# Edge-sort and aggregation one-hots: pair-interleaved layout, a smaller comparison table, and both payload words built on ScalarE

A Trainium2 kernel in raw Bass, reviewed for correctness before it was run.

## The reference

~~~python
import numpy as np
import jax
import jax.numpy as jnp
def _softmax(x, axis=-1):
    return jax.nn.softmax(x, axis=axis)
def _gelu(x):
    return jax.nn.gelu(x, approximate=True)
def _silu(x):
    return jax.nn.silu(x)
def _sigmoid(x):
    return jax.nn.sigmoid(x)
def _layernorm(x, axis=-1, eps=1e-05):
    m = jnp.mean(x, axis=axis, keepdims=True)
    v = jnp.var(x, axis=axis, keepdims=True)
    return (x - m) / jnp.sqrt(v + eps)
def _scatter_add(tgt, idx, src, axis=0):
    return tgt.at[idx].add(src)
def _segment_sum(src, seg, n):
    return jax.ops.segment_sum(src, seg, n)
kernel_name = 'mk_gnn_ffn_d1_gnn_r32_45f451'
def setup_inputs(seed: int=0):
    np.random.seed(seed)
    _w = jnp.asarray
    def _rec_inputs():
        import jax
        import jax.numpy as jnp
        _gk = jax.random.key(seed)
        x = -0.0002117 + 1 * jax.random.normal(jax.random.fold_in(_gk, 1), (3125, 256), jnp.float32)
        src = jax.random.randint(jax.random.fold_in(_gk, 2), (50000,), 0, 3125, jnp.int32)
        dst = jax.random.randint(jax.random.fold_in(_gk, 3), (50000,), 0, 3125, jnp.int32)
        _o = jnp.argsort(dst, stable=True)
        src = src[_o]
        dst = dst[_o]
        edge_weight = jax.random.uniform(jax.random.fold_in(_gk, 12), (50000,), jnp.float32, 0.0, 1)
        return (x, src, dst, edge_weight)
    x, src, dst, edge_weight = _rec_inputs()
    def _L0_gnn_setup():
        import jax, jax.numpy as jnp
        import numpy as np
        N_NODES = 3125
        N_EDGES = 100000
        DIM_IN = 256
        DIM_OUT = 256
        key = jax.random.key(seed)
        ks = jax.random.split(key, 8)
        feat_in = jax.random.normal(ks[0], (N_NODES, DIM_IN), dtype=jnp.float32)
        edge_row = jax.random.randint(ks[1], (N_EDGES,), 0, N_NODES, dtype=jnp.int32)
        edge_col = jax.random.randint(ks[2], (N_EDGES,), 0, N_NODES, dtype=jnp.int32)
        edge_val = jax.random.uniform(ks[3], (N_EDGES,), dtype=jnp.float32)
        s1 = 1.0 / np.sqrt(DIM_IN)
        s2 = 1.0 / np.sqrt(DIM_OUT)
        W1 = jax.random.normal(ks[4], (DIM_IN, DIM_OUT), dtype=jnp.float32) * s1
        b1 = jnp.zeros((DIM_OUT,), dtype=jnp.float32)
        W2 = jax.random.normal(ks[5], (DIM_OUT, DIM_OUT), dtype=jnp.float32) * s2
        b2 = jnp.zeros((DIM_OUT,), dtype=jnp.float32)
        eps = jnp.zeros((1,), dtype=jnp.float32)
        offset = jnp.zeros((DIM_OUT,), dtype=jnp.float32)
        scale = jnp.ones((DIM_OUT,), dtype=jnp.float32)
        return {'feat_in': feat_in, 'edge_row': edge_row, 'edge_col': edge_col, 'edge_val': edge_val, 'W1': W1, 'b1': b1, 'W2': W2, 'b2': b2, 'eps': eps, 'offset': offset, 'scale': scale}
    _L0_gnn_all = _L0_gnn_setup()
    _L0_gnn_in = {k: v for k, v in _L0_gnn_all.items() if k in ('W1', 'b1', 'W2', 'b2', 'eps', 'offset', 'scale')}
    del _L0_gnn_all
    def _L0_ffn_setup():
        import jax, jax.numpy as jnp
        import numpy as np
        TOP_K = 2
        LN_EPS = 1e-05
        key = jax.random.key(seed)
        ks = jax.random.split(key, 8)
        B, S, D, E, H = (16, 1024, 256, 8, 1024)
        x = jax.random.normal(ks[0], (B, S, D), dtype=jnp.float32)
        Wr = jax.random.normal(ks[1], (D, E), dtype=jnp.float32) * 0.1
        br = jnp.zeros((E,), dtype=jnp.float32)
        ln_g = jnp.ones((E, D), dtype=jnp.float32)
        ln_b = jnp.zeros((E, D), dtype=jnp.float32)
        W1 = jax.random.normal(ks[2], (E, D, H), dtype=jnp.float32) * (1.0 / np.sqrt(D))
        b1 = jnp.zeros((E, H), dtype=jnp.float32)
        W2 = jax.random.normal(ks[3], (E, H, D), dtype=jnp.float32) * (1.0 / np.sqrt(H))
        b2 = jnp.zeros((E, D), dtype=jnp.float32)
        return {'x': x, 'Wr': Wr, 'br': br, 'ln_g': ln_g, 'ln_b': ln_b, 'W1': W1, 'b1': b1, 'W2': W2, 'b2': b2}
    _L0_ffn_all = _L0_ffn_setup()
    _L0_ffn_in = {k: v for k, v in _L0_ffn_all.items() if k in ('Wr', 'br', 'ln_g', 'ln_b', 'W1', 'b1', 'W2', 'b2')}
    del _L0_ffn_all
    return {'x': x, 'src': src, 'dst': dst, 'edge_weight': edge_weight, 'L0_gnn_W1': _L0_gnn_in['W1'], 'L0_gnn_b1': _L0_gnn_in['b1'], 'L0_gnn_W2': _L0_gnn_in['W2'], 'L0_gnn_b2': _L0_gnn_in['b2'], 'L0_gnn_eps': _L0_gnn_in['eps'], 'L0_gnn_offset': _L0_gnn_in['offset'], 'L0_gnn_scale': _L0_gnn_in['scale'], 'L0_ffn_Wr': _L0_ffn_in['Wr'], 'L0_ffn_br': _L0_ffn_in['br'], 'L0_ffn_ln_g': _L0_ffn_in['ln_g'], 'L0_ffn_ln_b': _L0_ffn_in['ln_b'], 'L0_ffn_W1': _L0_ffn_in['W1'], 'L0_ffn_b1': _L0_ffn_in['b1'], 'L0_ffn_W2': _L0_ffn_in['W2'], 'L0_ffn_b2': _L0_ffn_in['b2']}
def reference(x, src, dst, edge_weight, L0_gnn_W1, L0_gnn_b1, L0_gnn_W2, L0_gnn_b2, L0_gnn_eps, L0_gnn_offset, L0_gnn_scale, L0_ffn_Wr, L0_ffn_br, L0_ffn_ln_g, L0_ffn_ln_b, L0_ffn_W1, L0_ffn_b1, L0_ffn_W2, L0_ffn_b2):
    import jax
    import jax.numpy as jnp
    def _L0_gnn_ref(feat_in, edge_row, edge_col, edge_val, W1, b1, W2, b2, eps, offset, scale):
        import jax, jax.numpy as jnp
        import numpy as np
        N_NODES = 3125
        N_EDGES = 100000
        DIM_IN = 256
        DIM_OUT = 256
        msg = edge_val[:, None] * feat_in[edge_col]
        aggr = jax.ops.segment_sum(msg, edge_row, num_segments=feat_in.shape[0])
        aggr = aggr + (1.0 + eps) * feat_in
        h = jnp.maximum(aggr @ W1 + b1, 0.0) @ W2 + b2
        h = jnp.maximum(h, 0.0)
        mean = jnp.mean(h, axis=1, keepdims=True)
        var = jnp.var(h, axis=1, keepdims=True) + 1e-10
        return (h - mean) * scale * jax.lax.rsqrt(var) + offset
    def _L0_ffn_ref(x, Wr, br, ln_g, ln_b, W1, b1, W2, b2):
        import jax, jax.numpy as jnp
        import numpy as np
        TOP_K = 2
        LN_EPS = 1e-05
        B, S, D = x.shape
        N = B * S
        xt = x.reshape(N, D)
        logits = xt @ Wr + br
        probs = jax.nn.softmax(logits, axis=-1)
        top_p, top_idx = jax.lax.top_k(probs, TOP_K)
        weights = top_p / top_p.sum(axis=-1, keepdims=True)
        mu = xt.mean(axis=-1, keepdims=True)
        var = ((xt - mu) ** 2).mean(axis=-1, keepdims=True)
        xn = (xt - mu) * jax.lax.rsqrt(var + LN_EPS)
        xe = xn[None, :, :] * ln_g[:, None, :] + ln_b[:, None, :]
        h = jax.nn.gelu(jnp.einsum('end,edh->enh', xe, W1) + b1[:, None, :], approximate=False)
        y = jnp.einsum('enh,ehd->end', h, W2) + b2[:, None, :]
        y_tok = jnp.transpose(y, (1, 0, 2))
        sel = jnp.take_along_axis(y_tok, top_idx[:, :, None], axis=1)
        out = (weights[:, :, None] * sel).sum(axis=1)
        return out.reshape(B, S, D)
    x = x + _L0_gnn_ref(_layernorm(x, axis=-1), src, dst, edge_weight, L0_gnn_W1, L0_gnn_b1, L0_gnn_W2, L0_gnn_b2, L0_gnn_eps, L0_gnn_offset, L0_gnn_scale)
    x = x + _L0_ffn_ref(_layernorm(x, axis=-1)[None], L0_ffn_Wr, L0_ffn_br, L0_ffn_ln_g, L0_ffn_ln_b, L0_ffn_W1, L0_ffn_b1, L0_ffn_W2, L0_ffn_b2)[0]
    return x
_drawn_inputs = setup_inputs
def setup_inputs(seed=0):
    import zlib
    import numpy as np
    out = dict(_drawn_inputs(seed))
    spreads = {'L0_gnn_b1': (0.0, 0.1),
     'L0_gnn_b2': (0.0, 0.1),
     'L0_gnn_offset': (0.0, 0.1),
     'L0_gnn_scale': (1.0, 0.2),
     'L0_ffn_br': (0.0, 0.1),
     'L0_ffn_ln_g': (1.0, 0.2),
     'L0_ffn_ln_b': (0.0, 0.1),
     'L0_ffn_b1': (0.0, 0.1),
     'L0_ffn_b2': (0.0, 0.1)}
    factors = {}
    for name, (base, spread) in spreads.items():
        noise = np.random.default_rng([zlib.crc32(name.encode()), seed]).standard_normal(out[name].shape)
        drawn = base * np.exp(spread * noise) if base else spread * noise
        out[name] = jnp.asarray(drawn.astype(out[name].dtype))
    for name, factor in factors.items():
        out[name] = (out[name] * factor).astype(out[name].dtype)
    return out
~~~

## The kernel before

This version passed the check below.

Parts that the change does not touch are left out, as marked.

~~~python
from contextlib import ExitStack
import numpy as np
import concourse.bass as bass
from concourse import mybir
ALU = mybir.AluOpType
ACT = mybir.ActivationFunctionType
AX_X = mybir.AxisListType.X
F32 = mybir.dt.float32
F16 = mybir.dt.float16
BF16 = mybir.dt.bfloat16
I32 = mybir.dt.int32
U32 = mybir.dt.uint32
P = 128
def moe_gnn_program(nc, x, src, dst, edge_weight, gW1, gb1, gW2, gb2, geps, goffset, gscale,
                    Wr, br, ln_g, ln_b, W1, b1, W2, b2, sum_d):
    N, D = x.shape
    E = src.shape[0]
    NE, _, H = W1.shape
    KC, HC = D // P, H // P
    NT = (N + P - 1) // P
    LAST = N - (NT - 1) * P
    NB = NT
    EC = (E + P - 1) // P
    EFULL = E // P
    EREST = E - EFULL * P
    CH = (80, 104, 104, EC - 288)
    NCH = len(CH)
    HB = 8
    T0 = [sum(CH[:c]) for c in range(NCH)]
    SN = [-(-(C + NB - 1) // HB) * HB for C in CH]
    SB = [sum(SN[:c]) for c in range(NCH)]
    STEPS = sum(SN)
    CMAX = max(CH) + max(CH) % 2
    assert max(SN) <= P and all(t % HB == 0 for t in T0)
    RG = 20
    RING = 32
    LEAD = 2 * HB
    SWB = 3
    LAG = 5
    SR = 2 * HB
    PACK = 4
    KOFF = (NT // 2 + 1) * P
    BIG = float(1 << 20)
    SHIFT = 14
    LOW = 11
    XSCALE = 1024.0
    KTOP = 2
    LN_EPS, GNN_EPS = 1e-5, 1e-10
    RC = KTOP * NT
    FT = (N * KTOP + NE * (P - 1)) // P
    XR = 4
    FT += -FT % XR
    WSCALE = 32.0
    WE = 2 * KC * H
    assert WE == 2 * HC * D
    PREP2 = 3
    LATE = (4, 5, 6, 7, 3)
    G = 5
    assert NT % G == 0
    xl_d = nc.dram_tensor("xl_d", (N, 2 * D), F16, kind="Internal").ap()
    xn_d = nc.dram_tensor("xn_d", (N + P, D), F32, kind="Internal").ap()
    biasrow_d = nc.dram_tensor("biasrow_d", (3, (NE + 1) * D), BF16, kind="Internal").ap()
    with ExitStack() as ctx:
        def sb(name, shape, dt):
            return ctx.enter_context(nc.sbuf_tensor(name, shape, dt))
        def sem(name):
            return ctx.enter_context(nc.semaphore(name))
        bank = [ctx.enter_context(nc.psum_tensor(f"bank{i}", [P, 512], F32)) for i in range(8)]
        Wall = sb("Wall", [P, 2 * NE * WE], F16)
        RA = sb("RA", [P, (NT + 1) * D], F32)
        RB = sb("RB", [P, NT * D], F32)
# ... lines 72 to 80 left out
        x_in = f32view(Wall, w2f, NT * D).rearrange("p (t d) -> p t d", d=D)
        x_parts = f32view(Wall, w2f + NT * D, NT * D).bitcast(F16).rearrange("p (t d) -> p t d", d=2 * D)
        ring = f32view(Wall, 2 * w2f - RING * D, RING * D).bitcast(F16)
        acc = RA[:, :].rearrange("p (t d) -> p t d", d=D)
        h2, xn = acc, acc
        x1 = RB[:, :].rearrange("p (t d) -> p t d", d=D)
        at = w2f + PREP2 * WE // 2
        gw1 = f32view(Wall, at, KC * D).rearrange("p (c n) -> p c n", c=KC)
# ... lines 89 to 91 left out
        gsc_bc, gof_bc = (f32view(Wall, at + k * D, D) for k in range(1, 3))
        assert at + 3 * D <= 2 * w2f - RING * D
        at = 0
        e_oh = []
        for k in range(2):
            e_oh.append(f32view(Wall, at, CMAX * NB // 2).bitcast(F16).rearrange("p (b t) -> p b t", b=NB))
            at += CMAX * NB // 2
        N2 = 32 + NB
        spread_d = []
        for k in range(3):
            spread_d.append(f32view(Wall, at, RG * NB // 2).bitcast(F16)[0:N2, :].rearrange("p (b t) -> p b t", b=NB))
            at += RG * NB // 2
        blk_rep = f32view(Wall, at, RG * NB // 2).bitcast(F16).rearrange("p (b t) -> p b t", b=NB)
        own_rep = f32view(Wall, at + RG * NB // 2, RG * NB // 2).bitcast(F16)[0:N2, :].rearrange("p (b t) -> p b t", b=NB)
        at += RG * NB
        incl, base = (f32view(Wall, at + k * P, P)[0:NB, :] for k in range(2))
        base_i, high_i = (f32view(Wall, at + k * P, P).bitcast(I32)[0:NB, :] for k in range(2, 4))
        at += 4 * P
        base_h = f32view(Wall, at, P // 2).bitcast(F16)[0:N2, :]
        at += P // 2
        unit_h = f32view(Wall, at, P // 2).bitcast(F16)[0:N2, :]
        own_h = f32view(Wall, at + P // 2, P // 2).bitcast(F16)[0:N2, 0:NB]
        at += P
        PAY = 4
        at += at % 2
        pay = [f32view(Wall, at + k * (EC + 1), EC) for k in range(2)]
        pay_h = [w.bitcast(F16).rearrange("p (c two) -> p c two", two=2) for w in pay]
        at += 2 * (EC + 1)
        lane_h, step_h = (f32view(Wall, at + k * (EC + 1) // 2, (EC + 1) // 2).bitcast(F16) for k in range(2))
        at += EC + 1
        lo_hot, hi_hot = (f32view(Wall, at + k * SR * P // 2, SR * P // 2).bitcast(F16)
                          .rearrange("p (s n c) -> p s n c", s=2, c=HB) for k in range(2))
        at += SR * P
        lo_word = f32view(Wall, at, SR * 2 * P).rearrange("p (s k n) -> p s k n", s=SR, k=2)
        at += SR * 2 * P
        pos_f, step_f = (f32view(Wall, at + k * P, P) for k in range(2))
        pos_i, pos_j = (f32view(Wall, at + k * P, P).bitcast(I32) for k in range(2, 4))
        at += 4 * P
        blk_h = f32view(Wall, at, (EC + 1) // 2).bitcast(F16)[:, 0:EC]
        at += (EC + 1) // 2
        blk_i = f32view(Wall, at, EC).bitcast(I32)
        at += EC
        off_zero = f32view(Wall, at, EC)
        at += EC
        w_s = f32view(Wall, at, EC)
        at += EC
        idx_s, idx_t = (f32view(Wall, at + k * P, P) for k in range(2))
        tile_hot = [f32view(Wall, at + k * P, P) for k in range(2, 4)]
        at += 4 * P
        sel = f32view(Wall, at, P).bitcast(F16)[0:NB, :]
        at += P
        after = f32view(Wall, at, P).bitcast(F16)[0:NB, :]
        at += P
        row_t = f32view(Wall, at, P)[0:1, :]
        row_i = f32view(Wall, at + P, P)[0:1, :].bitcast(I32)
        at += 2 * P
        small25 = f32view(Wall, at, 64)[0:NB, :]
        at += 64
        assert at <= w2f
        rank_s, first_n, last_n, pairs_n, some_n, ends_n, starts_n, delta_n, shift_n, down_n = (
            small25[:, k:k + 1] for k in range(10))
        first_i, last_i = (small25[:, k:k + 1].bitcast(I32) for k in range(12, 14))
        down_h, delta_h = (small25[:, k:k + 1].bitcast(F16)[:, 0:1] for k in range(14, 16))
        tile_col = f32view(Wall, at, 1)
        w_max = f32view(Wall, at + 1, 2)
        w_top = f32view(Wall, at + 3, 1)[0:1, :]
        w_exp = f32view(Wall, at + 4, 2).bitcast(I32)
        at += 8
        assert at <= w2f
        rec_all = gbuf[:, :, :].rearrange("p a d -> p (a d)")
        rec_i = rec_all[:, 0:EC].bitcast(I32)
        at = EC + 1
        rec_key, rec_w = (rec_all[:, at + k * STEPS // 2:at + (k + 1) * STEPS // 2].bitcast(F16) for k in range(2))
        rec_r = rec_all[:, at + STEPS:at + 2 * STEPS]
        at += 2 * STEPS
        above_big = rec_all[:, at:at + P // 2].bitcast(BF16)
        assert at + P // 2 <= 8 * D
        SWF = SWB * HB * P
        TABF = STEPS + STEPS // PACK
        REPF = HB * P // 2
        XEARLY = (NT * D - SWF - TABF - REPF) // D
        Sw = RB[:, NT * D - SWF:NT * D].bitcast(F16).rearrange("p (s k n c) -> p s k n c", s=SWB, k=2, c=HB)
        rep = RB[:, NT * D - SWF - TABF - REPF:NT * D - SWF - TABF].bitcast(F16).rearrange("p (n c) -> p n c", c=HB)
        blk_tab, slot_tab = (RB[0:1, NT * D - SWF - lo:NT * D - SWF - hi].bitcast(I32) for lo, hi in ((STEPS, 0), (TABF, STEPS)))
        xs = [RA[:, q * D:(q + 1) * D] for q in range(XR)]
        at = XR * D
        xhi, xlo, hhi, hlo, h32, ysb = [], [], [], [], [], []
        for q in range(2):
            for lst, n in ((xhi, D // 2), (xlo, D // 2), (hhi, H // 2), (hlo, H // 2)):
                lst.append(RA[:, at:at + n].bitcast(F16))
                at += n
            h32.append(RA[:, at:at + H])
            at += H
            ysb.append(RA[:, at:at + D])
            at += D
        assert at <= NT * D
        stages = [stage[:, :], f32view(Wall, (NE - 1) * WE // 2, KC * H)]
        def w2_staged(a, load=0):
            return stages[load % 2][:, a * H:(a + 1) * H].rearrange("p (c d) -> p c d", d=D)
        aggT, h1T, xT = ([rec_all[:, (2 * k + q) * D:(2 * k + q + 1) * D] for q in range(2)] for k in range(3))
        ident = sb("ident", [P, P], F32)
        ones = sb("ones", [P, P], F32)
        above = sb("above", [P, P], F32)
        upto = sb("upto", [32, 32], F32)
        iota_i = RA[:, 0:HB * P].bitcast(I32)
        iota_f = sb("iota_f", [P, P], F32)
        iota_h = sb("iota_h", [P, 256], F16)
        tile_at = sb("tile_at", [P, NT], F32)
        part_i = sb("part_i", [P, 1], F32)
        zero_h = sb("zero_h", [P, 256], F16)
        one_h = sb("one_h", [P, 1], F16)
        one_b = sb("one_b", [3, P], BF16)
        w_scale = sb("w_scale", [P, 1], F32)
        w_back = sb("w_back", [P, 1], F32)
        small = sb("small", [P, 4 * P], F32)
        exp_tab = sb("exp_tab", [1, FT // XR], I32)
        exp_row = sb("exp_row", [1, FT + XR + FT // XR], F32)
        biasT = sb("biasT", [P, P], F32)
        b1T = sb("b1T", [P, NE * HC], F32)
        BC = (NE + 1) * D // P
# ... lines 212 to 214 left out
        spare = sb("spare", [P, 1], F32)
        slot_tok = sb("slot_tok", [P, FT], I32)
        slot_gate = sb("slot_gate", [P, FT], F32)
        eps1 = sb("eps1", [P, 1], F32)
# ... lines 219 to 229 left out
        at += 96
        room_i, room_f = small[:, at:at + 33].bitcast(I32), small[:, at + 34:at + 67]
        at += 68
        past = small[0:32, at:at + P].bitcast(F16)
        assert at + P <= 4 * P
        rows_in = stage[:, 0:P]
        e_key, e_idx = (stage[:, (k + 1) * 400:(k + 1) * 400 + EC].bitcast(I32) for k in range(2))
        ew = stage[:, 1200:1200 + EC]
        rt = gbuf[:, :, :].rearrange("p a d -> p (a d)")
        def rslice(k, n):
# ... lines 240 to 256 left out
        SCH = RC // 5
# ... lines 258 to 363 left out
        FULL = (NT - 1) * P
        STORES = 16 * 2 * (NT // G + 1)
# ... lines 366 to 387 left out
        CONV = [(e, k, a) for e in range(NE) for k in range(2 if e < PREP2 else 1) for a in range(2)]
        CONV_LOAD = {}
        for e, k, a in CONV:
            CONV_LOAD.setdefault((e, k), len(CONV_LOAD))
        CONV_AT = {6 + (SN[-1] - 12) // 11 * (j // 2) + 5 * (j % 2): j for j in range(len(CONV))}
# ... lines 393 to 395 left out
        LATE_AT = {2 + 4 * j: j for j in range(2 * (len(LATE) - 1))}
        @block.sync
        def _(sp):
# ... lines 399 to 401 left out
            for a, t in ((src, e_key), (dst, e_idx), (edge_weight, ew)):
                sp.dma_start(t[0:EREST, EFULL:EC], a[EFULL * P:E].rearrange("(p c) -> p c", c=1)).then_inc(edges_in, 16)
            sp.wait_ge(const_done, 2)
            for g in range(NT // G):
# ... lines 406 to 428 left out
            for rows in (xn_d, sum_d):
                for h in range(KC):
                    sp.dma_start(rows[N:N + P, h * P:(h + 1) * P], zrow).then_inc(spare_zeroed, 16)
            sp.wait_ge(xl_stored, 16 * (NT // G + 1))
            sp.wait_ge(acc_set, NT // G)
# ... lines 434 to 463 left out
            for g in range(NT // G):
# ... lines 465 to 467 left out
                for rows, dst_d, ready in ((x1, sum_d, x1_done), (xn, xn_d, norm_out)):
# ... lines 469 to 472 left out
                    sp.dma_start(dst_d[at:at + full * P, :].rearrange("(t p) d -> p t d", p=P),
                                 rows[:, G * g:G * g + full, :]).then_inc(rows_stored, 16)
                    if last:
                        sp.dma_start(dst_d[FULL:N, :], rows[0:LAST, NT - 1, :]).then_inc(rows_stored, 16)
            sp.wait_ge(slot_hi_built, RC // SCH)
            sp.dma_start(b2rows, biasrow_d[:, 0:NE * D]).then_inc(b2_in, 16)
# ... lines 479 to 481 left out
        def _(pool):
            steps = [0]
            def link(ins):
                steps[0] += 1
                ins.then_inc(pool_step, 1)
                pool.wait_ge(pool_step, steps[0])
            pool.memset(e_key[:, EFULL:EC], 0)
            pool.memset(e_idx[:, EFULL:EC], 0)
            link(pool.memset(ew[:, EFULL:EC], 0.0))
            pool.nop().then_inc(const_done, 1)
            link(pool.memset(x_in[:, NT - 1, :], 0.0))
            pool.nop().then_inc(const_done, 1)
            link(pool.iota(iota_i[:, 0:256], [[1, 256]], base=0, channel_multiplier=0))
            link(pool.tensor_copy(iota_h[:, :], iota_i[:, 0:256]))
            pool.memset(one_h[:, :], 1.0)
            pool.memset(ones[:, :], 1.0)
            pool.memset(above[:, :], 1.0)
            pool.memset(upto[:, :], 1.0)
            pool.tensor_copy(iota_f[:, :], iota_i[:, 0:P])
            link(pool.memset(ident[:, :], 0.0))
            pool.affine_select(out=ident[:, :], in_=ident[:, :], compare_op=ALU.not_equal, fill=1.0, base=0,
                               pattern=[[-1, P]], channel_multiplier=1)
            pool.affine_select(out=above[:, :], in_=above[:, :], compare_op=ALU.is_ge, fill=0.0, base=-1,
                               pattern=[[1, P]], channel_multiplier=-1)
            link(pool.affine_select(out=upto[:, :], in_=upto[:, :], compare_op=ALU.is_ge, fill=0.0, base=0,
                                    pattern=[[1, 32]], channel_multiplier=-1))
            link(pool.tensor_scalar(above_big[:, :], ident[:, :], BIG, None, ALU.mult))
            link(pool.tensor_tensor(above_big[:, :], above_big[:, :], above[:, :], ALU.add))
            link(pool.iota(iota_i[:, 0:1], [[1, 1]], base=0, channel_multiplier=1))
            link(pool.tensor_copy(part_i[:, :], iota_i[:, 0:1]))
            link(pool.tensor_scalar(down_n, part_i[0:NB, :], -1.0, float(NB), ALU.mult, ALU.add))
            link(pool.tensor_copy(down_h, down_n))
            pool.memset(zero_h[:, :], 0.0)
            link(pool.memset(rows_in, 0.0))
            pool.nop().then_inc(const_done, 1)
            link(pool.iota(iota_i[:, 0:NT], [[1, NT]], base=0, channel_multiplier=0))
            pool.tensor_scalar(tile_at[:, :], iota_i[:, 0:NT], float(P), None, ALU.mult)
            pool.tensor_scalar(spare[:, :], part_i[:, :], float(N + 1), None, ALU.add)
            link(pool.memset(one_b[:, :], 1.0))
            link(pool.memset(unit_h, 0.0))
            link(pool.memset(unit_h[0:NB, :], 1.0))
            link(pool.memset(unit_h[32:N2, :], float(1 << LOW)))
            link(pool.memset(base_h, 0.0))
            link(pool.memset(own_h, 0.0))
            link(pool.tensor_copy(own_h[0:NB, :], ident[0:NB, 0:NB]))
            link(pool.tensor_copy(own_h[32:N2, :], ident[32:N2, 32:N2]))
            pool.nop().then_inc(const_done, 1)
            link(pool.iota(iota_i[:, 0:HB * P], [[1, P], [0, HB]], base=P, channel_multiplier=0))
            link(pool.tensor_copy(rep, iota_i[:, 0:HB * P].rearrange("p (n c) -> p n c", c=HB)))
            pool.nop().then_inc(const_done, 1)
            link(pool.tensor_copy(own_rep, own_h.rearrange("p (b a) -> p b a", a=1).to_broadcast([N2, NB, RG])))
            link(pool.tensor_copy(blk_rep, iota_h[:, 0:NB].rearrange("p (b a) -> p b a", a=1).to_broadcast([P, NB, RG])))
            pool.nop().then_inc(const_done, 1)
            for t in range(NT):
                pool.wait_ge(hi_rows, t + 1)
                pool.tensor_scalar(x_in[:, t, :], x_in[:, t, :], rstd[:, t:t + 1], nmr[:, t:t + 1], ALU.mult, ALU.add
                                   ).then_inc(xl_rows, 1)
                pool.wait_ge(xl_rows, t + 1)
                pool.tensor_tensor(x_parts[:, t, D:2 * D], x_in[:, t, :], x_parts[:, t, 0:D], ALU.subtract).then_inc(xl_done, 1)
            pool.wait_ge(xl_done, NT)
            pool.wait_ge(eps_ready, 1)
            for g in range(NT // G):
                rows = slice(G * g, G * (g + 1))
                pool.tensor_tensor(acc[:, rows, :], x_in[:, rows, :],
                                   eps1[:, 0:1].rearrange("p (a b) -> p a b", a=1).to_broadcast([P, G, D]), ALU.mult).then_inc(acc_set, 1)
            pool.wait_ge(acc_set, NT // G)
            pool.wait_ge(xl_stored, 16 * (NT // G + 1))
            for c in range(NCH):
                pool.wait_ge(recs_taken, c + 1)
                for t in range(T0[c], T0[c] + CH[c]):
                    if t >= RING:
                        of = max(k for k in range(NCH) if T0[k] <= t - RING)
                        k = t - RING - T0[of]
                        pool.wait_ge(agg_mm, SB[of] + (SN[of] if k == CH[of] - 1 else k + NB))
                    pool.indirect_dma_start(
                        out=ring[:, t % RING * 2 * D:(t % RING + 1) * 2 * D], out_offset=None, in_=xl_d,
# ... lines 558 to 560 left out
            for g in range(NT // G):
                pool.wait_ge(x_early, 16)
                if G * (g + 1) > XEARLY:
                    pool.wait_ge(x_late, 32)
                rows = x1[:, G * g:G * (g + 1), :]
                pool.tensor_tensor(rows, rows, gof_bc.rearrange("p (a d) -> p a d", a=1).to_broadcast([P, G, D]),
                                   ALU.add).then_inc(x_shift, 1)
            for t in range(NT):
# ... lines 569 to 573 left out
            for c in range(0, RC, 2):
                pool.tensor_scalar(slot_lo[:, c, :], iota_f[:, :], pos_lo[:, c:c + 1], None, ALU.is_equal
                                   ).then_inc(slot_lo_built, 1)
            pool.wait_ge(slots_ready, 1)
# ... lines 578 to 596 left out
        def _(pe):
# ... lines 598 to 616 left out
            def row_of_codes(c):
                pe.wait_ge(codes_ready, c + 1)
                mm(ranks[0:1, 192:192 + SN[c]], down_h, sel[:, 0:SN[c]], start=True, stop=True)
                mm(ranks[0:1, 320:320 + SN[c]], delta_h, sel[:, 0:SN[c]], start=True, stop=True)
                mm(ranks[0:SN[c], 450:451], sel[:, 0:SN[c]], delta_h, start=True, stop=True).then_inc(code_row, 1)
            def places(c, k):
                n = sum(groups(j) for j in range(c)) + k
# ... lines 624 to 645 left out
            def sort_step(c, k):
                n, s = T0[c] + k, (T0[c] + k) % SR
                pe.wait_ge(words_built, n + 1)
                if n % HB == 0:
                    pe.wait_ge(sort_built, n // HB + 1)
                if c and k == 0:
                    pe.wait_ge(idx_out, c)
                if k == 0:
                    for j in range(PAY):
                        mm(bank[0][:, j * P:j * P + SN[c]], zero_h[:, 0:P], zero_h[:, 0:SN[c]],
                           start=True, stop=False, skip_group_check=True)
                for j in range(PAY):
                    half = lo_word[:, s, j // 2, :].bitcast(F16).rearrange("p (n two) -> p n two", two=2)[:, :, 1 - j % 2]
                    m = mm(bank[0][:, j * P:j * P + SN[c]], half, hi_hot[:, n // HB % 2, 0:SN[c], n % HB],
                           start=False, stop=k == CH[c] - 1, skip_group_check=True)
                m.then_inc(sort_mm, 1)
            def turn_indices(c):
                pe.wait_ge(idx_out, c + 1)
                nc.tensor.transpose(misc[0:SN[c], 0:P], idx_s[:, 0:SN[c]], ident[:, :]).then_inc(idx_turned, 1)
            def indices_by_tile(c):
                pe.wait_ge(idx_back, c + 1)
                mm(misc[:, P:P + CH[c]], idx_t[0:SN[c], :], tile_hot[c % 2][0:SN[c], 0:CH[c]], start=True, stop=True).then_inc(idx_mm, 1)
            words = {}
            def ring_slot(c, i):
                h, k = divmod(SB[c] + i, PACK)
                if k == 0:
# ... lines 672 to 674 left out
                                                  skip_runtime_bounds_check_because="a word holds PACK slots of the ring")
                return (words[h] // RING ** k) % RING * (2 * D)
            def agg_step(c, i):
                n = SB[c] + i
                at = pe.snap(ring_slot(c, i))
                pe.wait_ge(sw_built, n + 1)
                if n >= 3:
                    pe.wait_ge(agg_added, n - 2)
                if i < CH[c]:
                    t = T0[c] + i
                    pe.wait_ge(gathered[t % RING], 16 * (t // RING + 1))
                o = bank[1 + n % 3][:, 0:D]
                high, low = (Sw[:, n // HB % SWB, k, :, n % HB] for k in range(2))
                mm(o, high, ring[:, bass.ds(at, D)], start=True, stop=False)
                mm(o, low, ring[:, bass.ds(at, D)], start=False, stop=False)
                mm(o, high, ring[:, bass.ds(at + D, D)], start=False, stop=True).then_inc(agg_mm, 1)
            def ln_b_product(j):
                e, k, a = CONV[j]
                load = CONV_LOAD[e, k]
                pe.wait_ge(staged[load % 2], 16 * (load // 2 + 1))
                if j:
                    pe.wait_ge(w_done, j)
                for hc in range(HC // 2):
                    for kc in range(KC):
                        w = kc * H + (HC // 2 * a + hc) * P
# ... lines 700 to 724 left out
            for c in range(NCH):
                k = 0
                for i in range(SN[c]):
                    agg_step(c, i)
                    if c + 1 < NCH:
# ... lines 730 to 825 left out
            def down(t, q, ex):
# ... lines 827 to 830 left out
                for hc in range(HC):
# ... lines 832 to 836 left out
                    if hc == HC - 2:
                        last = hlo[q][:, (HC - 1) * P:HC * P]
                        mm(bank[4 + q][:, 0:D], last, Wall[:, bass.ds(ew2 + (HC - 1) * 2 * D, D)], start=False, stop=False)
                    if hc == 0:
                        mm(bank[4 + q][:, 0:D], one_b[:, :], b2rows[:, bass.ds(eb, D)], start=False, stop=False)
# ... lines 842 to 862 left out
        def _(act):
# ... lines 864 to 867 left out
            def rows_high(lo, hi, nth):
                act.wait_ge(xl_scaled, nth)
                for t in range(lo, hi):
                    act.activation(x_parts[:, t, 0:D], x_in[:, t, :], ACT.Identity, bias=nmr[:, t:t + 1], scale=rstd[:, t:t + 1]
                                   ).then_inc(hi_rows, 1)
            root(1, 0, 2 * G)
            rows_high(0, 2 * G, 1)
            act.wait_ge(eps_in, 16)
            act.wait_ge(scale_ready, 1)
            act.activation(eps1[:, :], eps1[:, :], ACT.Copy, bias=1.0).then_inc(act_step, 1)
            act.wait_ge(act_step, 1)
            act.activation(eps1[:, :], eps1[:, :], ACT.Copy, scale=w_scale[:, 0:1]).then_inc(eps_ready, 1)
            def words(n):
                act.wait_ge(hot_built, n // HB + 1)
                act.activation(lo_word[:, n % SR, 0, :], lo_hot[:, n // HB % 2, :, n % HB], ACT.Copy, scale=pay[0][:, n:n + 1]
                               ).then_inc(words_built, 1)
            def sw_low(n):
                act.wait_ge(sw_hi, n // HB + 1)
                act.activation(Sw[:, n // HB % SWB, 1, :, n % HB], Sw[:, n // HB % SWB, 0, :, n % HB], ACT.Copy,
                               scale=rec_r[:, n:n + 1]).then_inc(sw_built, 1)
            for n in range(CH[0]):
                words(n)
                if n == HB - 1:
                    root(2, 2 * G, NT)
                    rows_high(2 * G, NT, 2)
                if n == SR:
                    act.wait_ge(bias_mm, 1)
                    act.activation(biasT[:, :], bank[7][:, 0:P], ACT.Copy).then_inc(bias_mm, 1)
            for n in range(LEAD):
                sw_low(n)
            for c in range(NCH - 1):
                k = 0
                for i in range(SN[c]):
                    while k < CH[c + 1] and sort_tick(c, k) <= i:
                        words(T0[c + 1] + k)
# ... lines 903 to 905 left out
            def w1_high(e, a, load):
                act.wait_ge(staged[load % 2], 16 * (load // 2 + 1))
                if e == NE - 1:
                    assert load % 2 == 0
                    act.wait_ge(w_done, 2 * load)
                act.activation(Wall[:, e * WE + a * H:e * WE + (a + 1) * H], stages[load % 2][:, a * H:(a + 1) * H], ACT.Copy,
                               scale=biasT[:, 64 + KC * e + a:65 + KC * e + a]).then_inc(w_hi, 1)
            def w2_high(e, a, load):
                act.wait_ge(staged[load % 2], 16 * (load // 2 + 1))
                act.activation(w2_part(e, a, 0), w2_staged(a, load), ACT.Copy, scale=WSCALE).then_inc(w_hi, 1)
            act.wait_ge(g_scaled, 1)
            act.wait_ge(recs_taken, NCH)
            for i in range(SN[-1]):
                if SB[-1] + i + LEAD < STEPS:
                    sw_low(SB[-1] + i + LEAD)
# ... lines 921 to 929 left out
            for n in range(-2, NT + 2 * G + 3):
                t = n + 2
                if 0 <= t < NT:
                    act.wait_ge(t_mm, t + 1)
                    if t >= 2:
                        act.wait_ge(h1_mm, t - 1)
                    act.activation(aggT[t % 2], bank[t % 2][:, 0:D], ACT.Copy, scale=w_back[:, 0:1]).then_inc(t_out, 1)
                t = n - 2 * G - 3
                if 0 <= t < NT:
                    act.wait_ge(r_mm, t + 1)
                    if t >= 2:
                        act.wait_ge(lg_mm, t - 1)
                    act.activation(xT[t % 2], bank[5 + t % 2][:, 0:D], ACT.Copy).then_inc(r_out, 1)
                t = n + 1
                if 0 <= t < NT:
# ... lines 945 to 974 left out
            def x_high(t, q):
                act.wait_ge(ft_mm, 2 + t + 1)
                act.wait_ge(up_mm, 2 * t + 2)
                act.activation(xhi[q], bank[6 + q][:, 0:D], ACT.Copy).then_inc(fx_hi, 1)
            def expert_word(group):
                return act.value_load(exp_tab[0:1, bass.ds(group, 1)], min_val=0, max_val=NE ** (XR + 1) - 1)
# ... lines 981 to 1003 left out
        def _(dve):
# ... lines 1005 to 1018 left out
            def column_hots(c, k):
# ... lines 1020 to 1022 left out
                dve.tensor_tensor(e_oh[c % 2][:, :, cols[0]:cols[-1] + 1], number,
                                  blk_h[:, c0:c0 + n].rearrange("p (a t) -> p a t", a=1).to_broadcast([P, NB, n]),
                                  ALU.is_equal).then_inc(oh_built, 1)
            def totals(c):
                C = CH[c]
# ... lines 1028 to 1030 left out
            def bases(c):
                C = CH[c]
# ... lines 1033 to 1046 left out
            def codes(c):
                C, S = CH[c], SN[c]
# ... lines 1049 to 1063 left out
            def step_table(c):
                C, S = CH[c], SN[c]
# ... lines 1066 to 1172 left out
            link(dve.tensor_copy(w_max[:, 0:1], bank[7][:, 200:201]))
            link(dve.tensor_scalar(w_exp[:, 0:1], w_max[:, 0:1].bitcast(I32), 23, 255, ALU.arith_shift_right, ALU.bitwise_and))
            link(dve.tensor_scalar(w_exp[:, 1:2], w_exp[:, 0:1], -1.0, 268.0, ALU.mult, ALU.add))
            link(dve.tensor_scalar(w_scale[:, :].bitcast(I32), w_exp[:, 1:2], 23, None, ALU.logical_shift_left))
            link(dve.tensor_scalar(w_exp[:, 0:1], w_exp[:, 0:1], -14.0 - 10.0, None, ALU.add))
            link(dve.tensor_scalar(w_back[:, :].bitcast(I32), w_exp[:, 0:1], 23, None, ALU.logical_shift_left))
            dve.nop().then_inc(scale_ready, 1)
            dve.wait_ge(const_done, 4)
# ... lines 1181 to 1196 left out
                if k >= 3:
                    spread(0, k)
                take_places(0, k)
            lanes(0)
            def scaled_coefficients(nth, lo, hi):
                coefficients(nth, lo, hi)
                link(dve.tensor_scalar(rstd[:, lo:hi], rstd[:, lo:hi], XSCALE, None, ALU.mult))
                link(dve.tensor_scalar(nmr[:, lo:hi], nmr[:, lo:hi], XSCALE, None, ALU.mult))
                dve.nop().then_inc(xl_scaled, 1)
            def sort_batch(j, w):
                n, s = j * HB, j % 2
                c = max(k for k in range(NCH) if T0[k] <= n)
                along = lambda a, rows: a[:, n:n + w].rearrange("p (a c) -> p a c", a=1).to_broadcast([P, rows, w])
                if j >= 2:
                    dve.wait_ge(sort_mm, n - HB)
                dve.tensor_tensor(lo_hot[:, s, :, 0:w], rep[:, :, 0:w], along(lane_h, P), ALU.is_equal).then_inc(hot_built, 1)
                dve.wait_ge(hot_built, j + 1)
                dve.tensor_tensor(lo_word[:, n % SR:n % SR + w, 1, :].rearrange("p c n -> p n c"), lo_hot[:, s, :, 0:w],
                                  along(pay[1], P), ALU.mult)
                dve.tensor_tensor(hi_hot[:, s, 0:SN[c], 0:w], rep[:, 0:SN[c], 0:w], along(step_h, SN[c]), ALU.is_equal
                                  ).then_inc(sort_built, 1)
            def records(c):
                S, at = SN[c], slice(SB[c], SB[c] + SN[c])
                dve.wait_ge(sort_mm, T0[c] + CH[c])
                node, high, index, low = (bank[0][:, j * P:j * P + S] for j in range(PAY))
                if c:
                    dve.wait_ge(idx_turned, c)
                dve.tensor_copy(idx_s[:, 0:S], index)
                dve.tensor_copy(rec_w[:, at], high)
                dve.tensor_copy(rec_key[:, at], node)
                link(dve.tensor_copy(step_f[:, 0:S], low))
                dve.nop().then_inc(idx_out, 1)
                link(dve.scalar_tensor_tensor(out=rec_r[:, at], in0=rec_w[:, at], scalar=0.0, in1=rec_w[:, at],
                                              op0=ALU.is_equal, op1=ALU.add))
                link(dve.reciprocal(rec_r[:, at], rec_r[:, at]))
                link(dve.tensor_tensor(rec_r[:, at], rec_r[:, at], step_f[:, 0:S], ALU.mult))
            def indices_back(c):
                dve.wait_ge(idx_turned, c + 1)
                dve.wait_ge(steps_ready, c + 1)
                link(dve.tensor_copy(idx_t[0:SN[c], :], bank[7][0:SN[c], 0:P]))
                dve.nop().then_inc(idx_back, 1)
            def indices(c):
# ... lines 1239 to 1251 left out
                    weight_halves(rest)
                    dve.nop().then_inc(payload_set, 1)
                    dve.wait_ge(const_done, 6)
                if n >= HB:
                    rank_part(1, n - HB)
                if n % HB == 0:
                    sort_batch(n // HB, HB)
            records(0)
            indices_back(0)
            indices(0)
            def sw_batch(j):
                n, s = j * HB, j % SWB
                along = lambda a: a[:, n:n + HB].rearrange("p (a c) -> p a c", a=1).to_broadcast([P, P, HB])
                if j >= SWB:
                    dve.wait_ge(agg_mm, (j - SWB + 1) * HB)
                link(dve.tensor_tensor(Sw[:, s, 0, :, :], rep, along(rec_key), ALU.is_equal))
                dve.tensor_tensor(Sw[:, s, 0, :, :], Sw[:, s, 0, :, :], along(rec_w), ALU.mult).then_inc(sw_hi, 1)
            def rows_of(n):
                return nc.s_assert_within(dve.value_load(blk_tab[0:1, n:n + 1]), min_val=0, max_val=NB * D,
                                          skip_runtime_bounds_check_because="a step's block is one of NB or the one after them")
            def agg_add(n, at):
                dve.wait_ge(agg_mm, n + 1)
                if n:
                    dve.wait_ge(agg_added, n)
                a = RA[:, bass.ds(at, D)]
                dve.tensor_tensor(a, a, bank[1 + n % 3][:, 0:D], ALU.add).then_inc(agg_added, 1)
            def w1_low(j):
                e, k, a = CONV[j]
                dve.wait_ge(w_hi, j + 1)
# ... lines 1281 to 1294 left out
            dve.wait_ge(acc_set, NT // G)
            link(dve.memset(RA[:, NT * D:], 0.0))
            for j in range(LEAD // HB):
                sw_batch(j)
            for c in range(NCH):
                k = 0
                for i in range(SN[c]):
                    if c + 2 < NCH:
                        rank_part(c + 2, i)
# ... lines 1304 to 1338 left out
            nstat = NT
            def row_stats(rows, t):
                dve.bn_stats(stats[:, t, :], rows[:, t, :]).then_inc(stats_done, 1)
            for n in range(NT + G + 1):
                u = n - G
# ... lines 1344 to 1506 left out
_OUT = ((3125, 256), "float32")
_SPARE = 128
def kernel(**inputs):
# ... lines 1510 to 1514 left out
    for name, a in inputs.items():
        a = np.ascontiguousarray(a)
        arrays[f"in_{name}"] = a
        args.append(nc.dram_tensor(f"in_{name}", a.shape, mybir.dt.from_np(a.dtype), kind="ExternalInput").ap())
    out = nc.dram_tensor("out_dram", (_OUT[0][0] + _SPARE, _OUT[0][1]), F32, kind="ExternalOutput").ap()
# ... lines 1520 to 1523 left out
~~~

## The change

The one-hot buffers `lo_hot`, `hi_hot` and `Sw` go from eight steps interleaved per lane to two, so TensorE and ScalarE read them at a stride of two f16 elements instead of eight. VectorE still writes runs of adjacent f16. The table `rep` shrinks from eight copies to two and is broadcast over the four pairs of a batch, which frees RB space for more early rows of x. The second payload product moves from VectorE to ScalarE, and a zeroed pad column lets the last, odd batch be built as whole pairs.

~~~diff
--- before.py
+++ after.py
@@ -118,10 +118,11 @@
         pay_h = [w.bitcast(F16).rearrange("p (c two) -> p c two", two=2) for w in pay]
         at += 2 * (EC + 1)
         lane_h, step_h = (f32view(Wall, at + k * (EC + 1) // 2, (EC + 1) // 2).bitcast(F16) for k in range(2))
         at += EC + 1
+        assert EC % 2 == 1
         lo_hot, hi_hot = (f32view(Wall, at + k * SR * P // 2, SR * P // 2).bitcast(F16)
-                          .rearrange("p (s n c) -> p s n c", s=2, c=HB) for k in range(2))
+                          .rearrange("p (s h n c) -> p s h n c", s=2, h=HB // 2, c=2) for k in range(2))
         at += SR * P
         lo_word = f32view(Wall, at, SR * 2 * P).rearrange("p (s k n) -> p s k n", s=SR, k=2)
         at += SR * 2 * P
         pos_f, step_f = (f32view(Wall, at + k * P, P) for k in range(2))
@@ -167,12 +168,12 @@
         above_big = rec_all[:, at:at + P // 2].bitcast(BF16)
         assert at + P // 2 <= 8 * D
         SWF = SWB * HB * P
         TABF = STEPS + STEPS // PACK
-        REPF = HB * P // 2
+        REPF = P
         XEARLY = (NT * D - SWF - TABF - REPF) // D
-        Sw = RB[:, NT * D - SWF:NT * D].bitcast(F16).rearrange("p (s k n c) -> p s k n c", s=SWB, k=2, c=HB)
-        rep = RB[:, NT * D - SWF - TABF - REPF:NT * D - SWF - TABF].bitcast(F16).rearrange("p (n c) -> p n c", c=HB)
+        Sw = RB[:, NT * D - SWF:NT * D].bitcast(F16).rearrange("p (s k h n c) -> p s k h n c", s=SWB, k=2, h=HB // 2, c=2)
+        rep = RB[:, NT * D - SWF - TABF - REPF:NT * D - SWF - TABF].bitcast(F16).rearrange("p (n c) -> p n c", c=2)
         blk_tab, slot_tab = (RB[0:1, NT * D - SWF - lo:NT * D - SWF - hi].bitcast(I32) for lo, hi in ((STEPS, 0), (TABF, STEPS)))
         xs = [RA[:, q * D:(q + 1) * D] for q in range(XR)]
         at = XR * D
         xhi, xlo, hhi, hlo, h32, ysb = [], [], [], [], [], []
@@ -192,9 +193,9 @@
         ident = sb("ident", [P, P], F32)
         ones = sb("ones", [P, P], F32)
         above = sb("above", [P, P], F32)
         upto = sb("upto", [32, 32], F32)
-        iota_i = RA[:, 0:HB * P].bitcast(I32)
+        iota_i = RA[:, 0:2 * P].bitcast(I32)
         iota_f = sb("iota_f", [P, P], F32)
         iota_h = sb("iota_h", [P, 256], F16)
         tile_at = sb("tile_at", [P, NT], F32)
         part_i = sb("part_i", [P, 1], F32)
@@ -525,10 +526,12 @@
             link(pool.memset(own_h, 0.0))
             link(pool.tensor_copy(own_h[0:NB, :], ident[0:NB, 0:NB]))
             link(pool.tensor_copy(own_h[32:N2, :], ident[32:N2, 32:N2]))
             pool.nop().then_inc(const_done, 1)
-            link(pool.iota(iota_i[:, 0:HB * P], [[1, P], [0, HB]], base=P, channel_multiplier=0))
-            link(pool.tensor_copy(rep, iota_i[:, 0:HB * P].rearrange("p (n c) -> p n c", c=HB)))
+            link(pool.iota(iota_i[:, 0:2 * P], [[1, P], [0, 2]], base=P, channel_multiplier=0))
+            link(pool.tensor_copy(rep, iota_i[:, 0:2 * P].rearrange("p (n c) -> p n c", c=2)))
+            pool.memset(lane_h[:, EC:], 0.0)
+            link(pool.memset(step_h[:, EC:], 0.0))
             pool.nop().then_inc(const_done, 1)
             link(pool.tensor_copy(own_rep, own_h.rearrange("p (b a) -> p b a", a=1).to_broadcast([N2, NB, RG])))
             link(pool.tensor_copy(blk_rep, iota_h[:, 0:NB].rearrange("p (b a) -> p b a", a=1).to_broadcast([P, NB, RG])))
             pool.nop().then_inc(const_done, 1)
@@ -655,9 +658,9 @@
                         mm(bank[0][:, j * P:j * P + SN[c]], zero_h[:, 0:P], zero_h[:, 0:SN[c]],
                            start=True, stop=False, skip_group_check=True)
                 for j in range(PAY):
                     half = lo_word[:, s, j // 2, :].bitcast(F16).rearrange("p (n two) -> p n two", two=2)[:, :, 1 - j % 2]
-                    m = mm(bank[0][:, j * P:j * P + SN[c]], half, hi_hot[:, n // HB % 2, 0:SN[c], n % HB],
+                    m = mm(bank[0][:, j * P:j * P + SN[c]], half, hi_hot[:, n // HB % 2, n % HB // 2, 0:SN[c], n % 2],
                            start=False, stop=k == CH[c] - 1, skip_group_check=True)
                 m.then_inc(sort_mm, 1)
             def turn_indices(c):
                 pe.wait_ge(idx_out, c + 1)
@@ -683,9 +686,9 @@
                 if i < CH[c]:
                     t = T0[c] + i
                     pe.wait_ge(gathered[t % RING], 16 * (t // RING + 1))
                 o = bank[1 + n % 3][:, 0:D]
-                high, low = (Sw[:, n // HB % SWB, k, :, n % HB] for k in range(2))
+                high, low = (Sw[:, n // HB % SWB, k, n % HB // 2, :, n % 2] for k in range(2))
                 mm(o, high, ring[:, bass.ds(at, D)], start=True, stop=False)
                 mm(o, low, ring[:, bass.ds(at, D)], start=False, stop=False)
                 mm(o, high, ring[:, bass.ds(at + D, D)], start=False, stop=True).then_inc(agg_mm, 1)
             def ln_b_product(j):
@@ -878,13 +881,15 @@
             act.wait_ge(act_step, 1)
             act.activation(eps1[:, :], eps1[:, :], ACT.Copy, scale=w_scale[:, 0:1]).then_inc(eps_ready, 1)
             def words(n):
                 act.wait_ge(hot_built, n // HB + 1)
-                act.activation(lo_word[:, n % SR, 0, :], lo_hot[:, n // HB % 2, :, n % HB], ACT.Copy, scale=pay[0][:, n:n + 1]
-                               ).then_inc(words_built, 1)
+                for k in range(2):
+                    last = act.activation(lo_word[:, n % SR, k, :], lo_hot[:, n // HB % 2, n % HB // 2, :, n % 2], ACT.Copy, scale=pay[k][:, n:n + 1])
+                last.then_inc(words_built, 1)
             def sw_low(n):
                 act.wait_ge(sw_hi, n // HB + 1)
-                act.activation(Sw[:, n // HB % SWB, 1, :, n % HB], Sw[:, n // HB % SWB, 0, :, n % HB], ACT.Copy,
+                high, low = (Sw[:, n // HB % SWB, k, n % HB // 2, :, n % 2] for k in range(2))
+                act.activation(low, high, ACT.Copy,
                                scale=rec_r[:, n:n + 1]).then_inc(sw_built, 1)
             for n in range(CH[0]):
                 words(n)
                 if n == HB - 1:
@@ -1205,16 +1210,16 @@
                 dve.nop().then_inc(xl_scaled, 1)
             def sort_batch(j, w):
                 n, s = j * HB, j % 2
                 c = max(k for k in range(NCH) if T0[k] <= n)
-                along = lambda a, rows: a[:, n:n + w].rearrange("p (a c) -> p a c", a=1).to_broadcast([P, rows, w])
+                h = (w + 1) // 2
+                number = lambda rows: rep[:, 0:rows, :].rearrange("p (a n) c -> p a n c", a=1).to_broadcast([P, h, rows, 2])
+                along = lambda a, rows: (a[:, n:n + 2 * h].rearrange("p (h a c) -> p h a c", a=1, c=2)
+                                         .to_broadcast([P, h, rows, 2]))
                 if j >= 2:
                     dve.wait_ge(sort_mm, n - HB)
-                dve.tensor_tensor(lo_hot[:, s, :, 0:w], rep[:, :, 0:w], along(lane_h, P), ALU.is_equal).then_inc(hot_built, 1)
-                dve.wait_ge(hot_built, j + 1)
-                dve.tensor_tensor(lo_word[:, n % SR:n % SR + w, 1, :].rearrange("p c n -> p n c"), lo_hot[:, s, :, 0:w],
-                                  along(pay[1], P), ALU.mult)
-                dve.tensor_tensor(hi_hot[:, s, 0:SN[c], 0:w], rep[:, 0:SN[c], 0:w], along(step_h, SN[c]), ALU.is_equal
+                dve.tensor_tensor(lo_hot[:, s, 0:h, :, :], number(P), along(lane_h, P), ALU.is_equal).then_inc(hot_built, 1)
+                dve.tensor_tensor(hi_hot[:, s, 0:h, 0:SN[c], :], number(SN[c]), along(step_h, SN[c]), ALU.is_equal
                                   ).then_inc(sort_built, 1)
             def records(c):
                 S, at = SN[c], slice(SB[c], SB[c] + SN[c])
                 dve.wait_ge(sort_mm, T0[c] + CH[c])
@@ -1260,13 +1265,16 @@
             indices_back(0)
             indices(0)
             def sw_batch(j):
                 n, s = j * HB, j % SWB
-                along = lambda a: a[:, n:n + HB].rearrange("p (a c) -> p a c", a=1).to_broadcast([P, P, HB])
+                number = rep.rearrange("p (a n) c -> p a n c", a=1).to_broadcast([P, HB // 2, P, 2])
+                along = lambda a: (a[:, n:n + HB].rearrange("p (h a c) -> p h a c", a=1, c=2)
+                                   .to_broadcast([P, HB // 2, P, 2]))
                 if j >= SWB:
                     dve.wait_ge(agg_mm, (j - SWB + 1) * HB)
-                link(dve.tensor_tensor(Sw[:, s, 0, :, :], rep, along(rec_key), ALU.is_equal))
-                dve.tensor_tensor(Sw[:, s, 0, :, :], Sw[:, s, 0, :, :], along(rec_w), ALU.mult).then_inc(sw_hi, 1)
+                high = Sw[:, s, 0, :, :, :]
+                link(dve.tensor_tensor(high, number, along(rec_key), ALU.is_equal))
+                dve.tensor_tensor(high, high, along(rec_w), ALU.mult).then_inc(sw_hi, 1)
             def rows_of(n):
                 return nc.s_assert_within(dve.value_load(blk_tab[0:1, n:n + 1]), min_val=0, max_val=NB * D,
                                           skip_runtime_bounds_check_because="a step's block is one of NB or the one after them")
             def agg_add(n, at):
~~~

## The check

The check is the build for the chip, then a run in the instruction-level simulator with its race detector on. The run must end, and the outputs must be finite and agree with the reference within bounds. The ways it can end:

A. it passes
B. a data race: two accesses to the same memory (SBUF, PSUM or DRAM) that nothing orders, a PSUM bank conflict among them
C. a semaphore race: a wait that different increments can meet, or an increment or clear that is not ordered with a wait and can change what the wait sees
D. deadlock or hang: instructions wait on each other for ever, whether the build finds the cycle, the simulator stops, or the run times out
E. NaN or inf turns up in an output or on the way
F. wrong values: finite, but they differ from the reference by more than the check allows
G. a read of memory that was never written or still holds another tile's data, or an access out of bounds
H. the build refuses the kernel: no space, an operand or instruction that the hardware rules do not allow, or a check of the builder such as low-precision accumulation
I. the chip stops the program with an error

## The review, before the run

Sizes first. E = 50000 gives EC = 391 and CH = (80, 104, 104, 103). T0 = 0, 80, 184, 288, SN = 104, 128, 128, 128 and STEPS = 488.

**Layouts.**
- `lo_hot` and `hi_hot` hold 2048 f16 each, which is 2·4·128·2. `Sw` holds 6144, which is 3·2·4·128·2. `rep` holds 256 in REPF = 128 floats. All fit.
- A batch writes `a[n0 + 2h + c]` into `[h, :, c]`. Readers use `n % HB // 2` and `n % 2`. Batches start at multiples of 8, so parity and pair agree. All visible readers (`sort_step`, `agg_step`, `words`, `sw_low`) were converted.

**Odd tail.** Only the batch at n = 384 has w = 7, so h = 4 and it reads `lane_h[:, 384:392]`. The views hold 392 f16, and column 391 is now zeroed by Pool. The `const_done` increment follows the linked second memset, and Pool finishes in order. DVE already had to wait for that increment to use `rep`. The pad value 0 never equals 128..255, so the extra column is zero, and no step reads it.

**lo_word, the changed producer.**
- ACT writes both words, and `last.then_inc(words_built, 1)` fires once per n, so PE's `wait_ge(words_built, n + 1)` still counts correctly. ACT is FIFO, so the second write implies the first.
- Slot n % 16 was read by PE at step n − 16. DVE waits `sort_mm >= n - HB` before `lo_hot`, and ACT waits `hot_built`, so that read is over before either word is overwritten.
- `lo_hot` itself is reused only after PE consumed batch j − 2, and PE had waited for ACT.
- `pay[1]` gets the same ordering as `pay[0]`: DVE's payload work comes before the `hot_built` increment.

**Dropped DVE wait on hot_built.** It protected the removed multiply. `hi_hot` reads `rep` and `step_h`. `step_h` would be exposed only if its write were unlinked with no later link before the batch. `scaled_coefficients` and `records` both link, and for chunk 1 `records(0)` comes before its batches in the code shown. `sort_built` still covers `hi_hot`.

**Payload numerics.** 1.0 × an fp32 word is exact, and `pay[0]` already takes this path. A zero index half makes the word subnormal. Losing it would drop only the low f16 of that word's weight.

**RB.** Sw starts at 3328, the tables at 2718 and `rep` at 2590. XEARLY moves from 8 to 10, and rows 0..9 end at 2560, below `rep`. The Pool test `G * (g + 1) > XEARLY` is false for g = 1, where rows 5..9 are exactly early, and true from g = 2. Row 10 onward overlaps `rep`, but the late load also had to wait for Sw and the old `rep`.

**iota_i.** Visible uses need at most 256 words, and 256 remain. Each use is linked before Pool writes `acc` over it.

**Sw.** `agg_mm >= (j - SWB + 1) * HB` still guards reuse, and `sw_hi` and `sw_built` counts are unchanged. ACT writing one step beside PE reading its neighbour in the same 4-byte word already happened in the old layout.

**Operand shape.** The `tensor_tensor` patterns are now partition plus three free dims. The Trainium skill's page on DVE scalar operands describes `s3s3d3_tt` as three 3-D patterns. The SBUF page says partitions come from dim 0 alone, with later dims as element steps. Three free dims should therefore encode. The size-1 dim in `(h a c)` is broadcast the way existing code does with `a=1`.

**Deadlock.** The only wait added is Pool's own, through `link` on the second memset, and one was removed. Apart from one more `pool_step` increment, semaphore totals are the same.

**Least trust:** the code not shown. That means a leftover use of `rep`, `Sw` or a wide `iota_i`, or the early x load with ten rows, and after that the 4-D broadcast operands.

Chances: A 86%, B 4%, C 1%, D 1%, E 1%, F 2%, G 2%, H 3%, I 0%.

Forecast: A.

## The result

The version passed the check. It also gave the right result on a Trainium2 chip.

## An earlier try

An earlier version of this change read memory that it had not written, or went out of bounds:

~~~text
RuntimeError: Attempt to read data for sbuf tensor Wall (id: 6) accessed memory that's partially uninitialized
~~~

From that version to this one:

~~~diff
--- before.py
+++ after.py
@@ -113,18 +113,19 @@
         own_h = f32view(Wall, at + P // 2, P // 2).bitcast(F16)[0:N2, 0:NB]
         at += P
         PAY = 4
         at += at % 2
         pay = [f32view(Wall, at + k * (EC + 1), EC) for k in range(2)]
         pay_h = [w.bitcast(F16).rearrange("p (c two) -> p c two", two=2) for w in pay]
         at += 2 * (EC + 1)
         lane_h, step_h = (f32view(Wall, at + k * (EC + 1) // 2, (EC + 1) // 2).bitcast(F16) for k in range(2))
         at += EC + 1
+        assert EC % 2 == 1
         lo_hot, hi_hot = (f32view(Wall, at + k * SR * P // 2, SR * P // 2).bitcast(F16)
                           .rearrange("p (s h n c) -> p s h n c", s=2, h=HB // 2, c=2) for k in range(2))
         at += SR * P
         lo_word = f32view(Wall, at, SR * 2 * P).rearrange("p (s k n) -> p s k n", s=SR, k=2)
         at += SR * 2 * P
         pos_f, step_f = (f32view(Wall, at + k * P, P) for k in range(2))
         pos_i, pos_j = (f32view(Wall, at + k * P, P).bitcast(I32) for k in range(2, 4))
         at += 4 * P
         blk_h = f32view(Wall, at, (EC + 1) // 2).bitcast(F16)[:, 0:EC]
@@ -522,18 +523,20 @@
             link(pool.memset(unit_h[0:NB, :], 1.0))
             link(pool.memset(unit_h[32:N2, :], float(1 << LOW)))
             link(pool.memset(base_h, 0.0))
             link(pool.memset(own_h, 0.0))
             link(pool.tensor_copy(own_h[0:NB, :], ident[0:NB, 0:NB]))
             link(pool.tensor_copy(own_h[32:N2, :], ident[32:N2, 32:N2]))
             pool.nop().then_inc(const_done, 1)
             link(pool.iota(iota_i[:, 0:2 * P], [[1, P], [0, 2]], base=P, channel_multiplier=0))
             link(pool.tensor_copy(rep, iota_i[:, 0:2 * P].rearrange("p (n c) -> p n c", c=2)))
+            pool.memset(lane_h[:, EC:], 0.0)
+            link(pool.memset(step_h[:, EC:], 0.0))
             pool.nop().then_inc(const_done, 1)
             link(pool.tensor_copy(own_rep, own_h.rearrange("p (b a) -> p b a", a=1).to_broadcast([N2, NB, RG])))
             link(pool.tensor_copy(blk_rep, iota_h[:, 0:NB].rearrange("p (b a) -> p b a", a=1).to_broadcast([P, NB, RG])))
             pool.nop().then_inc(const_done, 1)
             for t in range(NT):
                 pool.wait_ge(hi_rows, t + 1)
                 pool.tensor_scalar(x_in[:, t, :], x_in[:, t, :], rstd[:, t:t + 1], nmr[:, t:t + 1], ALU.mult, ALU.add
                                    ).then_inc(xl_rows, 1)
                 pool.wait_ge(xl_rows, t + 1)
~~~

## Which parts matter

Each of these was run through the same check:

- the change without its part at lines 529 to 530 (from `link(pool.iota(iota_i[:, 0:HB * P], [[1, P], [0, HB]], base=P, channel`) of the kernel before: was refused by the build ("IndexError: slice (Some(0), Some(1024), None) for dimension 1 is out of range [0, 256] for [128, 256] /   line 1526, in kernel: moe_gnn_program(nc, *args, out) /   line 482, in moe_gnn_program: @block.gpsimd")
- the change without its part at lines 882 to 886 (from `act.activation(lo_word[:, n % SR, 0, :], lo_hot[:, n // HB % 2, :, n %`) of the kernel before: was refused by the build ("AssertionError: activation free size mismatch: AP[0] has 128 elements per partition, AP[1] has 8 elements per partition /   line 1526, in kernel: moe_gnn_program(nc, *args, out) /   line 865, in moe_gnn_program: @block.scalar")
- the change without its part at lines 1209 to 1268 (from `along = lambda a, rows: a[:, n:n + w].rearrange("p (a c) -> p a c", a=`) of the kernel before: was refused by the build ("IndexError: slice (Some(0), Some(8), None) for dimension 2 is out of range [0, 2] for [128, 128, 2] /   line 1525, in kernel: moe_gnn_program(nc, *args, out) /   line 1008, in moe_gnn_program: @block.vector")

## Why

The risk that showed itself was the odd tail. EC is 391 and the chunks start at 0, 80, 184 and 288, so every batch holds eight steps except the last, at n = 384, where w = 7. `h = (w + 1) // 2` makes that four pairs, and `a[:, n:n + 2 * h]` reads columns 384 to 391. Column 391 lies past the last edge column.

The earlier try had the same pair layout without the two pad memsets. It stopped with "accessed memory that's partially uninitialized" on Wall, where `lane_h` and `step_h` live. The diff from that try to this version adds only `assert EC % 2 == 1` and those memsets, so they are what closed the fault. Neither memset was tried alone (not run).

The memsets come before the increment of `const_done` that already announced `rep`. Pool waits on the second one through `link`. The value 0 cannot match `rep`, which holds 128 to 255, and no step reads the extra column. `assert EC % 2 == 1` guards the pad's existence: each view holds 392 f16, one more than EC.

`sw_batch` has no such tail. STEPS is 488, or 61 batches of eight, and `records` writes all `SN[c]` columns of a chunk.

`lo_word` has tight reuse. For batch j at n = 8j, DVE waits for `sort_mm` to reach n − 8, so steps up to n − 9 are done. ACT then overwrites slots last used by steps n − 16 to n − 9. The bound meets exactly. `lo_hot` rests on the same wait, because PE waited for `words_built`, hence for ACT's read, at each of those steps.

`last.then_inc(words_built, 1)` still gives one increment per step against `words_built, n + 1`. An increment on both activations would let PE run ahead of the words (not run).

In the printed lines, the dropped wait on `hot_built` in DVE protected the multiply that moved to ACT. Whether it also covered a write of `step_h` stands in lines left out; the passing run supports dropping it.

In RB, `rep` now starts at 2590, and XEARLY = 10 rows end at 2560. The Pool test `G * (g + 1) > XEARLY` is false at g = 1, whose rows 5 to 9 are all early.

The runs with a part left out were all refused by the build over shapes. With the old `words`, `lo_hot[:, n // HB % 2, :, n % HB]` leaves h and c, which is 4 × 2 = 8 elements against 128, as the message says. The old table fill asks for 1024 columns of a 256-column `iota_i`. The old `sort_batch` asks for eight copies from a two-copy `rep`. These show that each of those three parts must travel with the new layout; they test no ordering.

What orders the writes of `pay[1]` before ACT's new read, and how the early x load is sized, stand in lines left out. The passing run, with the race detector on, supports them; the printed lines do not show them. Whether leaving the PE slices unconverted would be refused was not run. No timing is shown.

## On a chip

A simulator pass alone leaves open whether the chip runs the three-free-dimension operands as meant and whether ScalarE keeps `pay[1]` words that are subnormal. The stated right result on a Trainium2 chip bears out the operands; nothing shown tells whether a subnormal word occurred, or how the earlier try without the pad memsets would behave there. The Trainium skill's VectorE page says a same-engine read after a write can be stale on silicon without a semaphore; in `sw_batch` the `link` between the compare and the multiply is there for this, though DVE's definition of `link` is among the lines left out.

## The review in hindsight

The forecast was right, and the deciding step was the odd-tail paragraph. It counted the last batch to w = 7, saw the read reach `lane_h[:, 384:392]`, and found column 391 zeroed before the `const_done` increment. The earlier try's message names only Wall, but the memsets of that column in `lane_h` and `step_h` are what the diff adds, so the evidence points to this read.

There is one real weakness. The line that `pay[1]` "gets the same ordering as `pay[0]`" was stated as checked, with no line quoted. The change turned a read of `pay[1]` by DVE into a read by ACT, so the writes of `pay[1]` now had to be ordered before ACT. The code that would show it lies in parts left out, so the point belonged with the least-trusted places. The run closed it.

## What to carry to other kernels

When a batch is rounded up to whole pairs, count the last batch and check that every source column it reads has been written, even if nothing consumes the result: the earlier try failed on exactly such a column. When a buffer's layout changes, convert the fill, the writer and every reader together; each of the three parts that was left out alone was refused by the build over shapes. Those refusals say nothing about ordering, so semaphore counts still have to be worked out by hand.
